# A change to a kernel

A Trainium2 kernel in raw Bass. Each change is traced through the code before it is run; then its result is given, and at the end why.

## The inputs

From the reference program:

~~~python
kernel_name = 'mk_adj_resnorm_d2_adj_r2_55b89d'
~~~

The reference program's inputs, by name, type and shape:

~~~text
x: float32 [8, 1024, 384]
adj: float32 [8, 1024, 1024]
L0_gnn_wq: float32 [384, 384]
L0_gnn_bq: float32 [384]
L0_gnn_wk: float32 [384, 384]
L0_gnn_bk: float32 [384]
L0_gnn_wv: float32 [384, 384]
L0_gnn_bv: float32 [384]
L0_gnn_wo: float32 [384, 384]
L0_gnn_bo: float32 [384]
L0_gnn_w1: float32 [384, 1536]
L0_gnn_b1: float32 [1536]
L0_gnn_w2: float32 [1536, 384]
L0_gnn_b2: float32 [384]
L0_gnn_alpha1: float32 [384]
L0_gnn_gamma1: float32 [384]
L0_gnn_alpha2: float32 [384]
L0_gnn_gamma2: float32 [384]
L1_gnn_Wq: float32 [384, 384]
L1_gnn_bq: float32 [384]
L1_gnn_Wk: float32 [384, 384]
L1_gnn_bk: float32 [384]
L1_gnn_Wv: float32 [384, 384]
L1_gnn_bv: float32 [384]
L1_gnn_beta: float32 []
~~~

## The kernel

This version passes the check below. Parts that the changes do not touch are left out, as marked.

~~~python
from contextlib import ExitStack
import concourse.bass as bass
from concourse import mybir
F32 = mybir.dt.float32
F32R = mybir.dt.float32r
ALU = mybir.AluOpType
ACT = mybir.ActivationFunctionType
P = 128
B, N, D = 8, 1024, 384
FF = 1536
QT = N // P
KT = D // P
CH = 512
NC = N // CH
TPC = CH // P
FT = FF // P
HEADS = (8, 12)
HD = (D // HEADS[0], D // HEADS[1])
GROUP = (2, 4)
VCOL = (64, 32)
RMS_EPS, LN_EPS = 1e-6, 1e-5
MASKED = -9e15
BIG = 3.0e38
STEPS = [QT * h for h in HEADS]
STEP0 = [0, STEPS[0]]
NSTEP = sum(STEPS)
GROUPS = [STEPS[l] // GROUP[l] for l in (0, 1)]
GROUP0 = [0, GROUPS[0]]
NGROUP = sum(GROUPS)
QK = 2 * KT
UNITS = ([("x", k, 0) for k in range(KT)] + [("qk", u, 0) for u in range(2)] + [("v", t, 0) for t in range(TPC - 1)]
         + [("x", k, 1) for k in range(KT)] + [("v", TPC - 1, 0)] + [("qk", u, 1) for u in range(2)]
         + [unit for j in range(QT - TPC) for unit in (("qk", 2 + j, 0), ("qk", 2 + j, 1), ("v", TPC + j, 1))])
PROJ = len(UNITS)
SPLIT = PROJ - QT
TR = 2 * NC * KT
HU = NC * FT
LAST = 4
YS = HU - LAST - 1
ROOTS = 4 * QT
AHEAD = 3
TS = AHEAD + 1
PV_PARTS = (1, 4)
PTS = 8
AS = 2
ADJ_USES = QT // AS
STAT_LAG, LN_LAG = 1, 3
def done(kind, i, c):
    return UNITS.index((kind, i, c)) + 1
def bank_of(l, n):
    return ((7, 4, 5, 6, 0, 1, 2, 3) if l == 1 else (2, 3, 0, 1, 4, 5, 6, 7))[n % 8]
def head_pieces(layer, m):
    hd, out, d = HD[layer], [], m * P
    while d < (m + 1) * P:
        n = min(hd - d % hd, (m + 1) * P - d)
        out.append((d - m * P, d // hd, d % hd, n))
        d += n
    return out
def head_tile(layer, h):
    return ((h + 1) * HD[layer] - 1) // P
def stack_copies(layer, is_k):
    if layer == 0:
        return [(0, 1, 0), (0, 1, 48), (1, 2, 0), (1, 2, 48)] if is_k else [(0, 0, 0), (1, 0, 48)]
    return [(0, 1, 0), (0, 1, 32), (1, 1, 64)] if is_k else [(0, 0, 0), (1, 0, 32), (0, 0, 64)]
HELPED = (5, 12)
def stack_dmas(layer, m, is_k):
    out = []
    for row, h, off, n in head_pieces(layer, m):
        for part, blk, at in stack_copies(layer, is_k):
            queue = int((len(out) + 1) * HELPED[0] // HELPED[1] > len(out) * HELPED[0] // HELPED[1])
            out.append((row, n, part, blk, h, at + off, queue))
    return out
def stack_sem(layer, m, is_k):
    return 2 if (layer, m, is_k) == (1, KT - 1, 1) else is_k
def staged(layer, m, s, queue):
    tiles = [(l, i) for l in range(layer + 1) for i in range(KT if l < layer else m + 1)]
    return 16 * sum(d[-1] == queue for l, i in tiles for w in range(2) if stack_sem(l, i, w) == s
                    for d in stack_dmas(l, i, w))
def gnn_kernel(nc, x, adj, wq0, bq0, wk0, bk0, wv0, bv0, wo, bo, w1, b1, w2, b2, al1, ga1, al2, ga2,
               wq1, bq1, wk1, bk1, wv1, bv1, beta, out):
    with ExitStack() as ctx:
        def sb(name, shape, dt=F32, at=ctx):
            return at.enter_context(nc.sbuf_tensor(name, shape, dt))
        def sem(name):
            return ctx.enter_context(nc.semaphore(name))
        def dram(name, shape):
            return nc.dram_tensor(name, shape, F32, kind="Internal").ap()
# ... lines 88 to 91 left out
        X = sb("X", [P, QT, D])
        O = sb("O", [P, QT, D])
        V = sb("V", [P, QT, D])
# ... lines 95 to 101 left out
        ident = sb("ident", [P, P])
        nmax = sb("nmax", [P, QT, HEADS[1]])
        rsum = sb("rsum", [P, QT, HEADS[1]])
        OT = sb("OT", [P, 2, P])
# ... lines 106 to 114 left out
        PT = sb("PT", [P, PTS, QT, P], at=attn)
        T = sb("T", [P, TS, N], at=attn)
        sb("below_wqk", [P, P + P], at=attn)
        maskt = sb("maskt", [P, N], at=attn)
        A = sb("A", [P, AS, N], at=attn)
# ... lines 120 to 128 left out
        ps = ctx.enter_context(nc.psum_tensor("ps", [P, 8, CH], F32))
        def f32(ap):
            return ap.bitcast(F32)
# ... lines 132 to 145 left out
        proj_ready = sem("proj_ready")
        proj_hi = sem("proj_hi")
        proj_done = sem("proj_done")
        stacked = [[sem(f"stacked_{w}_{e}") for w in ("q", "k", "last")] for e in ("sync", "gpsimd")]
        adj_in = [sem(f"adj_in{i}") for i in range(AS)]
        mask_step = sem("mask_step")
        mask_ready = sem("mask_ready")
        scores_ready = sem("scores_ready")
        sum_ready = sem("sum_ready")
        exp_ready = sem("exp_ready")
        pt_ready = sem("pt_ready")
        pt_evacA = sem("pt_evacA")
        pt_evacB = sem("pt_evacB")
        pv_ready = sem("pv_ready")
        ot_evac = sem("ot_evac")
        ob_ready = sem("ob_ready")
        recip_ready = sem("recip_ready")
        norm_done = sem("norm_done")
        wo_in = sem("wo_in")
        ff_in = [sem(f"ff_in{f}") for f in range(FT)]
        tr_ready = sem("tr_ready")
        tr_hi = sem("tr_hi")
        tr_lo = sem("tr_lo")
        ao_ready = sem("ao_ready")
        pre1_ready = sem("pre1_ready")
# ... lines 171 to 193 left out
        def rows(w):
            return w.rearrange("(k p) n -> p k n", p=P)
        PIECES = []
# ... lines 197 to 206 left out
        NP_ = len(PIECES)
        PW = 2 * KT * D
        def split_view(i, part):
            s = arena[:, (i % 3) * PW:(i % 3 + 1) * PW]
            kind = PIECES[i][3]
            if kind == "cols":
                return s.rearrange("p (m h k c) -> p h k m c", m=KT, h=2, k=KT)[:, part]
            if kind == "rows":
                return s.rearrange("p (h k n) -> p h k n", h=2, k=KT)[:, part]
            return s.rearrange("p (f h n) -> p h f n", f=KT, h=2)[:, part]
        def raw_view(i):
            v = raw[i % 3]
            if PIECES[i][3] == "cols":
                return v.rearrange("p (k m c) -> p k m c", k=KT, m=KT)
            return v.rearrange("p (k n) -> p k n", k=KT)
        def all_split(q):
            return 16 * sum(piece_outs(j) for j in range(q, NP_, 3))
        def piece_outs(i):
            return len(PIECES[i][2])
        def outs_before(i):
            return sum(piece_outs(j) for j in range(i % 3, i + 1, 3))
        def stack(layer, block, h):
            c = (block * HEADS[layer] + h) * N
            return arena[0:96, c:c + N]
        def v_cols(layer, h):
            return slice(h * HD[layer], (h + 1) * HD[layer])
        def last_of_group(layer, s):
            return s < STEPS[layer] and s % GROUP[layer] == GROUP[layer] - 1
        def wait_alone(eng, sem_, value):
            eng.wait_ge(sem_, value)
            eng.sem_inc(waits_passed, 1)
        def first_weights(sp, l):
            for u in range(4):
                sp.dma_start(f32(wqk[:, u, :]), d_qk[l, u // 2, u % 2]).then_inc(wqk_in[u], 16)
            sp.dma_start(f32(wv[:]).rearrange("p h k n -> p (h k n)"), d_v[l]).then_inc(wv_in, 16)
        def store_and_next(sp, b, t):
            sp.wait_ge(x_free, b * QT + t + 1)
            nb = (b + 1) % B
            sp.dma_start(X[:, t, :], x[nb, t * P:(t + 1) * P, :]).then_inc(x_in[t], 16)
            sp.wait_ge(out_ready, b * QT + t + 1)
            sp.dma_start(out[b, t * P:(t + 1) * P, :], O[:, t, :]).then_inc(out_done[t], 16)
        def copy_stacks(eng, b, l, u, mine):
            m, is_k = u // 2, u % 2
            wait_alone(eng, proj_done, b * 2 * PROJ + l * PROJ + done("qk", u, 1))
            for row, n, part, blk, h, at, queue in stack_dmas(l, m, is_k):
                if queue == mine:
                    dst = arena[at:at + n, (blk * HEADS[l] + h) * N:(blk * HEADS[l] + h + 1) * N]
                    eng.dma_start(f32(dst), f32(staging(l, u, part)[row:row + n, :])
                                  ).then_inc(stacked[queue][stack_sem(l, m, is_k)], 16)
        def wait_stacks(eng, b, l, m, is_k):
            for s in (is_k,) if stack_sem(l, m, is_k) == is_k else (is_k, 2):
                for queue in range(2):
                    eng.wait_ge(stacked[queue][s], b * staged(1, KT - 1, s, queue) + staged(l, m, s, queue))
        def o_space(i):
            return O[:].rearrange("p t n -> p (t n)")[:, i * N:(i + 1) * N]
        def staging(l, u, part):
            if (l, u) != (1, QK - 1):
                return stg[:, u % 2, part, :]
            return wqk[:, 2:4, :].rearrange("p i n -> p (i n)")[:, 0:N] if part else o_space(0).bitcast(F32R)
        def adj_rows(l, t):
            return o_space(1) if l == 1 and t == 0 else A[:, (t + 1) % AS, :]
        def pt_slot(i):
            return (i + PTS // 2) % PTS
        def acts_b(l, i):
            return l == 1 and (i % 4 == 1 or i % 12 == 7)
        def rms(link, b, idx, t, gain):
            nc.vector.wait_ge(rms_ready, b * 2 * QT + idx + 1)
            link(nc.vector.scalar_tensor_tensor(out=O[:, t, :], in0=O[:, t, :], scalar=stat[:, t, 2:3], in1=gain,
                                                op0=ALU.mult, op1=ALU.mult))
        def layer_stats(b, src, idx, t):
            nc.vector.bn_stats(stat[:, t, 4:10], src).then_inc(stats_step, 1)
            wait_alone(nc.vector, stats_step, b * 2 * QT + idx + 1)
            nc.vector.bn_aggr(stat[:, t, 10:12], stat[:, t, 4:10]).then_inc(var_ready, 1)
        def layer_norm(b, src, dst, idx, t):
            nc.vector.wait_ge(ln_ready, b * 2 * QT + idx + 1)
            return nc.vector.tensor_scalar(dst, src, stat[:, t, 10:11], stat[:, t, 12:13], ALU.subtract, ALU.mult)
        def inverse_root(pool, b, n, src, eps, dst):
            nc.gpsimd.tensor_tensor(src, src, eps, ALU.add).then_inc(root_step, 1)
            pool.wait_ge(root_step, b * ROOTS + n)
            return nc.gpsimd.tensor_tensor(dst, src, powc, ALU.pow)
        def lo_tr(dve, b, k):
            c, kt = k % (NC * KT) // KT, k % KT
            dve.wait_ge(tr_hi, b * TR + k + 1)
            dve.tensor_tensor(xT1[:, c, 1, kt, :], ps[:, tr_bank(k), :], f32(xT1[:, c, 0, kt, :]), ALU.subtract
                              ).then_inc(tr_lo, 1)
        def tail_sum(dve, b, t):
            dve.wait_ge(pre2_ready, b * QT + t + 1)
            dve.wait_ge(y_rows, b * QT + t + 1)
            dve.tensor_tensor(O[:, t, :], ps[:, t % TPC, 0:D], O[:, t, :], ALU.add).then_inc(res_ready, 1)
        def tail_norms(dve, b, link, t):
            rms(link, b, QT + t, t, al2_b)
            dve.wait_ge(pool_step, b * QT + t + 1)
            link(dve.tensor_tensor(O[:, t, :], O[:, t, :], X[:, t, :], ALU.add))
            layer_stats(b, O[:, t, :], t, t)
        def tail_end(dve, b, t):
            layer_norm(b, O[:, t, :], X[:, t, :], t, t).then_inc(x_ready, 1)
        def lo_unit(dve, b, l, n):
            kind, i, c = UNITS[n]
            src, sl = ps[:, bank_of(l, n), :], slice(c * CH, (c + 1) * CH)
            if kind == "v":
                dve.wait_ge(proj_ready, b * 2 * PROJ + l * PROJ + n + 1)
# ... lines 308 to 318 left out
        def feed_forward(b, link):
# ... lines 320 to 322 left out
            def x1(t):
                rms(link, b, t, t, al1_b)
                dve.tensor_tensor(O[:, t, :], O[:, t, :], ga1_b, ALU.add).then_inc(x1_ready, 1)
            for t in range(QT):
                dve.wait_ge(pre1_ready, b * QT + t + 1)
                dve.wait_ge(ao_ready, b * QT + t + 1)
                dve.tensor_tensor(O[:, t, :], ps[:, ao_bank(t), 0:D], O[:, t, :], ALU.add).then_inc(res_ready, 1)
                if t >= 2:
                    x1(t - 2)
# ... lines 332 to 359 left out
        def tr_bank(k):
            if k < NC * KT:
                return k
            return (7, 0, 1)[k % KT] if k < NC * KT + KT else 7
        def ao_bank(t):
            return (6 + t) % 8
        def out_stats(b, t):
            nc.vector.wait_ge(x_free, b * QT + t + 1)
            layer_stats(b, O[:, t, :], QT + t, t)
        def transposed_unit(pe, k):
            c, kt = k % (NC * KT) // KT, k % KT
            for j in range(TPC):
                mm = pe.transpose(ps[:, tr_bank(k), j * P:(j + 1) * P], O[:, c * TPC + j, kt * P:(kt + 1) * P], ident[:])
            mm.then_inc(tr_ready, 1)
        block = ctx.enter_context(nc.Block())
        @block.sync
        def _(sp):
# ... lines 377 to 395 left out
            with nc.Fori(0, B, engines=[sp.engine], hint_back_edge=True) as b:
                for l in (0, 1):
# ... lines 398 to 411 left out
                    for t in range(1, QT):
                        if t >= AS:
                            sp.wait_ge(sum_ready, b * NSTEP + STEP0[l] + (t - AS + 1) * HEADS[l])
                        sp.dma_start(adj_rows(l, t), adj[b, t * P:(t + 1) * P, :]).then_inc(adj_in[t % AS], 16)
                        if l == 1 and t >= 3:
                            store_and_next(sp, b, t - 3)
                    if l == 0:
                        sp.wait_ge(sum_ready, b * NSTEP + STEPS[0])
                        sp.dma_start(f32(wos[:]).rearrange("p h k n -> p (h k n)"), d_o).then_inc(wo_in, 16)
                        sp.wait_ge(scores_ready, b * NSTEP + STEPS[0])
                        for f in range(FT):
                            w = 2 * half
                            sp.dma_start(f32(arena[:, f * w:(f + 1) * w]), d_ff[f]).then_inc(ff_in[f], 16)
                    else:
                        store_and_next(sp, b, QT - 3)
                        sp.wait_ge(sum_ready, b * NSTEP + NSTEP)
                        wait_alone(sp, pt_ready, b * 2 * NSTEP + 2 * NSTEP)
                        first_weights(sp, 0)
                        for t in range(QT - 2, QT):
# ... lines 431 to 433 left out
            for i in range(4):
                sp.wait_ge(wqk_in[i], 16 * (2 * B * (2 if i < 2 else 1) + 1))
            sp.wait_ge(wv_in, 16 * (2 * B + 1))
            for t in range(QT):
                sp.wait_ge(x_in[t], 16 * (B + 1))
        @block.gpsimd
        def _(pool):
            nc.gpsimd.memset(ident[:], 0.0).then_inc(ident_zero, 1)
            pool.wait_ge(ident_zero, 1)
            nc.gpsimd.affine_select(out=ident[:], in_=ident[:], compare_op=ALU.not_equal, fill=1.0, base=0,
# ... lines 444 to 461 left out
            with nc.Fori(0, B, engines=[pool.engine], hint_back_edge=True) as b:
                for u in range(QK):
                    copy_stacks(pool, b, 0, u, 1)
                def x_plus_bo(t):
                    pool.wait_ge(tr_ready, b * TR + (t // TPC + 1) * KT)
                    nc.gpsimd.tensor_tensor(O[:, t, :], X[:, t, :], bo_b, ALU.add).then_inc(pre1_ready, 1)
# ... lines 468 to 489 left out
                def mask(t):
                    rows_, m = adj_rows(1, t), maskt[:]
                    if t == 1:
                        pool.wait_ge(proj_ready, b * 2 * PROJ + PROJ + done("qk", QK - 1, 1))
                    pool.wait_ge(mask_ready, b * QT + t)
                    wait_alone(pool, adj_in[t % AS], b * 32 * ADJ_USES + 16 * (ADJ_USES + t // AS + 1))
                    nc.gpsimd.tensor_scalar(m, rows_, 0.0, MASKED, ALU.is_le, ALU.mult).then_inc(mask_step, 1)
                    wait_alone(pool, mask_step, b * 2 * (QT - 1) + 2 * t - 1)
                    nc.gpsimd.tensor_scalar(rows_, rows_, betac[:, 0:1], None, ALU.mult).then_inc(mask_step, 1)
                    pool.wait_ge(mask_step, b * 2 * (QT - 1) + 2 * t)
                    nc.gpsimd.tensor_tensor(rows_, rows_, m, ALU.add).then_inc(mask_ready, 1)
                for u in range(QK):
                    copy_stacks(pool, b, 1, u, 1)
                for t in range(1, QT + 2):
                    if t < QT:
                        mask(t)
                    if t >= 2:
                        pool.wait_ge(norm_done, b * NGROUP + GROUP0[1] + (t - 1) * (HEADS[1] // GROUP[1]))
                        nc.gpsimd.tensor_tensor(O[:, t - 2, :], O[:, t - 2, :], X[:, t - 2, :], ALU.add).then_inc(x_free, 1)
                        pool.wait_ge(var_ready, b * 2 * QT + QT + t - 1)
# ... lines 510 to 512 left out
        def _(act):
            act.wait_ge(bias_in, 16 * 6)
            for l in (0, 1):
                nc.scalar.mul(bqk[:, l, 0, :], bqk[:, l, 0, :], float(HD[l]) ** -0.5).then_inc(w_scaled, 1)
            scaled = 2
            for i in range(NP_):
                act.wait_ge(raw_in[i % 3], 16 * (i // 3 + 1))
                if PIECES[i][1] is not None:
                    nc.scalar.mul(raw[i % 3], raw[i % 3], PIECES[i][1]).then_inc(w_scaled, 1)
                    scaled += 1
                    act.wait_ge(w_scaled, scaled)
                if i >= 3:
                    act.wait_ge(split_out[i % 3], 16 * outs_before(i - 3))
                nc.scalar.copy(split_view(i, 0), raw_view(i)).then_inc(w_hi, 1)
            def hi_unit(b, l, n):
                kind, i, c = UNITS[n]
                if kind == "v":
                    return
                act.wait_ge(proj_ready, b * 2 * PROJ + l * PROJ + n + 1)
                src, sl = ps[:, bank_of(l, n), :], slice(c * CH, (c + 1) * CH)
                if kind == "x":
                    nc.scalar.copy(xT[:, 0, i, sl], src).then_inc(proj_hi, 1)
                else:
                    m, is_k = i // 2, i % 2
                    if c == 0 and m > 0 and (l, i) != (1, QK - 1):
                        wait_stacks(act, b, l, m - 1, is_k)
                    nc.scalar.activation(staging(l, i, 0)[:, sl], src, ACT.Identity,
                                         bias=bqk[:, l, is_k, m:m + 1]).then_inc(proj_hi, 1)
            for n in range(KT):
                hi_unit(0, 0, n)
            def hi_tr(b, k):
                act.wait_ge(tr_ready, b * TR + k + 1)
                nc.scalar.copy(xT1[:, k % (NC * KT) // KT, 0, k % KT, :], ps[:, tr_bank(k), :]).then_inc(tr_hi, 1)
            with nc.Fori(0, B, engines=[act.engine], hint_back_edge=True) as b:
                for l in (0, 1):
                    for n in range(KT, PROJ):
                        hi_unit(b, l, n)
                    n = STEPS[l]
                    for i in range(-2, n + GROUP[l] + 2):
                        if i > GROUP[l] and last_of_group(l, i - GROUP[l] - 1):
                            g = (i - GROUP[l] - 1) // GROUP[l]
                            act.wait_ge(pv_ready, b * NGROUP + GROUP0[l] + g + 1)
                            if g >= 2:
                                act.wait_ge(ob_ready, b * NGROUP + GROUP0[l] + g - 1)
                            nc.scalar.copy(OT[:, g % 2, :], ps[:, 6 + g % 2, 0:P]).then_inc(ot_evac, 1)
                        if i == n:
                            for k in range(KT):
                                if l == 0:
                                    hi_tr(b, k)
                                else:
                                    hi_unit(b, 2, k)
                        if 0 <= i < n:
                            act.wait_ge(pt_ready, b * 2 * NSTEP + 2 * (STEP0[l] + i) + 1)
                            if i >= PTS:
                                act.wait_ge(pv_ready, b * NGROUP + GROUP0[l] + (i - PTS) // GROUP[l] + 1)
                            if i == PTS // 2:
                                for q in range(2):
                                    wait_stacks(act, b, l, KT - 1, q)
                            nc.scalar.copy(PT[:, pt_slot(i), 0:4, :], ps[:, 4, :].rearrange("p (k q) -> p k q", k=4)
                                           ).then_inc(pt_evacA, 1)
                            if acts_b(l, i):
                                act.wait_ge(pt_ready, b * 2 * NSTEP + 2 * (STEP0[l] + i) + 2)
                                nc.scalar.copy(PT[:, pt_slot(i), 4:8, :], ps[:, 5, :].rearrange("p (k q) -> p k q", k=4)
                                               ).then_inc(pt_evacB, 1)
                        s = i + 2
                        if s < n:
                            t, h = s // HEADS[l], s % HEADS[l]
                            act.wait_ge(sum_ready, b * NSTEP + STEP0[l] + s + 1)
                            nc.scalar.activation(T[:, s % TS, :], T[:, s % TS, :], ACT.Exp, bias=nmax[:, t, h:h + 1],
                                                 scale=-1.0, accum_out=rsum[:, t, h:h + 1]).then_inc(exp_ready, 1)
                    if l == 0:
                        def square(idx, t):
                            act.wait_ge(res_ready, b * 2 * QT + idx + 1)
                            if idx >= 1:
                                act.wait_ge(sq_ready, b * 2 * QT + idx)
                            nc.scalar.activation(sq, O[:, t, :], ACT.Square, scale=float(D) ** -0.5,
                                                 accum_out=stat[:, t, 0:1]).then_inc(sq_ready, 1)
# ... lines 590 to 596 left out
                        for k in range(HU):
                            f = k % FT
                            bank = ps[:, 4 + k % 3, :]
                            act.wait_ge(h_ready, b * HU + k + 1)
                            if k >= 2:
                                act.wait_ge(h_lo, b * HU + k - 1)
                            nc.scalar.activation(hs[:, k % 2, :], bank, ACT.Silu, bias=b1c[:, f:f + 1]).then_inc(silu_ready, 1)
                            if k >= LAST:
                                if k - LAST == FT - 1:
                                    act.wait_ge(y_rows, b * QT + TPC)
                                else:
                                    act.wait_ge(y_step, b * YS + k - LAST + 1 - (k - LAST >= FT))
                            nc.scalar.activation(hT[:, k % LAST, 0, :], bank, ACT.Silu, bias=b1c[:, f:f + 1]).then_inc(h_hi, 1)
                            if 2 <= k < 2 + KT:
                                hi_tr(b, NC * KT + KT + k - 2)
                            if k >= FT + 1 and k - FT - 1 < TPC:
                                square(QT + k - FT - 1, k - FT - 1)
                        for n in range(KT):
                            hi_unit(b, 1, n)
                        for j in range(TPC):
                            square(QT + TPC + j, TPC + j)
        @block.vector
        def _(dve):
            dve.wait_ge(consts_in, 16 * 8)
            for i in range(NP_):
                dve.wait_ge(w_hi, i + 1)
                nc.vector.tensor_tensor(split_view(i, 1), raw_view(i), f32(split_view(i, 0)),
                                        ALU.subtract).then_inc(w_lo, 1)
            for n in range(KT):
                lo_unit(dve, 0, 0, n)
            LINKS = QT * 3 + 1
            with nc.Fori(0, B, engines=[dve.engine], hint_back_edge=True) as b:
                chain = [0]
                def link(ins):
                    chain[0] += 1
                    ins.then_inc(dve_step, 1)
                    dve.wait_ge(dve_step, b * LINKS + chain[0])
                for l in (0, 1):
                    for n in range(KT, PROJ):
                        lo_unit(dve, b, l, n)
                        if l == 1 and n == PROJ - QT:
                            dve.wait_ge(adj_in[0], b * 32 * ADJ_USES + 16 * (ADJ_USES + 1))
                            link(dve.tensor_scalar(o_space(2), adj_rows(1, 0), 0.0, MASKED, ALU.is_le, ALU.mult))
                            dve.scalar_tensor_tensor(out=adj_rows(1, 0), in0=adj_rows(1, 0), scalar=betac[:, 0:1],
                                                     in1=o_space(2), op0=ALU.mult, op1=ALU.add).then_inc(mask_ready, 1)
                    n = STEPS[l]
                    G, hd, vc = GROUP[l], HD[l], VCOL[l]
                    for i in range(-AHEAD, n + G + 2 + LN_LAG + 1):
                        s = i + AHEAD
                        if s < n:
                            t, h = s // HEADS[l], s % HEADS[l]
                            if h == 0:
                                if l == 1:
                                    dve.wait_ge(mask_ready, b * QT + t + 1)
                                else:
                                    dve.wait_ge(adj_in[t % AS], b * 32 * ADJ_USES + 16 * (t // AS + 1))
                            if s >= TS:
                                dve.wait_ge(pt_ready, b * 2 * NSTEP + 2 * (STEP0[l] + s - TS) + 2)
                            wait_alone(dve, scores_ready, b * NSTEP + STEP0[l] + s + 1)
                            nc.vector.tensor_tensor_reduce(
                                T[:, s % TS, :].rearrange("p (a n) -> p a n", a=2), ps[:, 2 * (s % 2):2 * (s % 2) + 2, :],
                                adj_rows(l, t).rearrange("p (a n) -> p a n", a=2), -1.0, BIG, ALU.add, ALU.min,
                                nmax[:, t, h:h + 1]).then_inc(sum_ready, 1)
                        if 0 <= i < n and not acts_b(l, i):
                            dve.wait_ge(pt_ready, b * 2 * NSTEP + 2 * (STEP0[l] + i) + 2)
                            if i >= PTS:
                                dve.wait_ge(pv_ready, b * NGROUP + GROUP0[l] + (i - PTS) // G + 1)
                            if i == PTS // 2:
                                for q in range(2):
                                    wait_stacks(dve, b, l, KT - 1, q)
                            nc.vector.tensor_copy(PT[:, pt_slot(i), 4:8, :], ps[:, 5, :].rearrange("p (k q) -> p k q", k=4)
                                                  ).then_inc(pt_evacB, 1)
                        if i == n:
                            for k in range(KT):
                                if l == 0:
                                    lo_tr(dve, b, k)
                                else:
                                    lo_unit(dve, b, 2, k)
                        if i >= 2 and last_of_group(l, i - 2):
                            g = (i - 2) // G
                            t, h0 = g * G // HEADS[l], g * G % HEADS[l]
                            dve.wait_ge(exp_ready, b * NSTEP + STEP0[l] + i - 1)
                            nc.vector.reciprocal(rsum[:, t, h0:h0 + G], rsum[:, t, h0:h0 + G]).then_inc(recip_ready, 1)
                        if i >= G + 2 and last_of_group(l, i - G - 2):
                            g = (i - G - 2) // G
                            t, h0 = g * G // HEADS[l], g * G % HEADS[l]
                            dve.wait_ge(recip_ready, b * NGROUP + GROUP0[l] + g + 1)
                            dve.wait_ge(ob_ready, b * NGROUP + GROUP0[l] + g + 1)
                            nc.vector.tensor_tensor(
                                O[:, t, h0 * hd:(h0 + G) * hd].rearrange("p (h d) -> p h d", h=G),
                                ps[:, 6 + g % 2, 0:P].rearrange("p (h d) -> p h d", h=G)[:, :, 0:hd],
                                rsum[:, t, h0:h0 + G].unsqueeze(2).to_broadcast([P, G, hd]),
                                ALU.mult).then_inc(norm_done, 1)
                        if l == 1:
                            for lag, part in ((STAT_LAG, out_stats), (LN_LAG, layer_norm)):
                                e = i - G - 2 - lag
                                if 0 <= e < n and e % HEADS[1] == HEADS[1] - 1:
                                    t = e // HEADS[1]
                                    if part is out_stats:
                                        out_stats(b, t)
                                    else:
                                        layer_norm(b, O[:, t, :], O[:, t, :], QT + t, t).then_inc(out_ready, 1)
                    if l == 0:
                        feed_forward(b, link)
                assert chain[0] == LINKS, chain[0]
        @block.tensor
        def _(pe):
            pe.wait_ge(consts_ready, 1)
            def split_product(dst, a_hi, a_lo, b_hi, b_lo, first, last):
                pe.matmul(dst, a_hi, b_hi, start=first, stop=False)
                pe.matmul(dst, a_hi, b_lo, start=False, stop=False)
                return pe.matmul(dst, a_lo, b_hi, start=False, stop=last)
            def project(b, l, n):
                kind, i, c = UNITS[n]
                at = bank_of(l, n)
                bank = ps[:, at, :]
                if n >= 8:
                    pe.wait_ge(proj_done, b * 2 * PROJ + l * PROJ + n - 7)
# ... lines 715 to 728 left out
                elif kind == "qk":
# ... lines 730 to 736 left out
                    for k in range(KT):
                        mm = split_product(bank, w[:, 0, k, :], w[:, 1, k, :], xT[:, 0, k, sl], xT[:, 1, k, sl],
                                           k == 0, k == KT - 1)
                else:
                    if i == 0:
                        pe.wait_ge(wv_in, b * 32 + l * 16 + 16)
                    sl = slice(i * P, (i + 1) * P)
                    for k in range(KT):
                        mm = split_product(bank[:, 0:D], xT[:, 0, k, sl], xT[:, 1, k, sl], wv[:, 0, k, :], wv[:, 1, k, :],
                                           k == 0, k == KT - 1)
                mm.then_inc(proj_ready, 1)
            for n in range(KT):
                project(0, 0, n)
            with nc.Fori(0, B, engines=[pe.engine], hint_back_edge=True) as b:
                for l in (0, 1):
                    for n in range(KT, PROJ):
                        project(b, l, n)
                    n, G, vc = STEPS[l], GROUP[l], VCOL[l]
                    pe.wait_ge(proj_done, b * 2 * PROJ + (l + 1) * PROJ)
                    for i in range(-AHEAD, n + G + 2):
                        s = i + AHEAD
                        if s < n:
                            t, h = s // HEADS[l], s % HEADS[l]
                            if s >= 2:
                                pe.wait_ge(sum_ready, b * NSTEP + STEP0[l] + s - 1)
                            if t == 0 and (h == 0 or head_tile(l, h) > head_tile(l, h - 1)):
                                for q in range(2):
                                    wait_stacks(pe, b, l, head_tile(l, h), q)
                            q_s = stack(l, 0, h)[:, t * P:(t + 1) * P]
                            for c in range(NC):
                                dst, sl = ps[:, 2 * (s % 2) + c, :], slice(c * CH, (c + 1) * CH)
                                mm = pe.matmul(dst, q_s, stack(l, 1, h)[:, sl], start=True, stop=(l == 1))
                                if l == 0:
                                    mm = pe.matmul(dst, q_s, stack(l, 2, h)[:, sl], start=False, stop=True)
                            mm.then_inc(scores_ready, 1)
                        if 0 <= i < n:
                            pe.wait_ge(exp_ready, b * NSTEP + STEP0[l] + i + 1)
                            for part, evac in ((0, pt_evacA), (1, pt_evacB)):
                                if i >= 1:
                                    pe.wait_ge(evac, b * NSTEP + STEP0[l] + i)
                                for k in range(4):
                                    kk = part * 4 + k
                                    mm = pe.transpose(ps[:, 4 + part, k * P:(k + 1) * P],
                                                      T[:, i % TS, kk * P:(kk + 1) * P], ident[:])
                                mm.then_inc(pt_ready, 1)
                        if i > G and last_of_group(l, i - G - 1):
                            g = (i - G - 1) // G
                            pe.wait_ge(ot_evac, b * NGROUP + GROUP0[l] + g + 1)
                            pe.transpose(ps[:, 6 + g % 2, 0:P], OT[:, g % 2, :], ident[:]).then_inc(ob_ready, 1)
                        if i == n:
                            pe.wait_ge(sum_ready, b * NSTEP + STEP0[l] + n)
                            if l == 0:
                                pe.wait_ge(norm_done, b * NGROUP + GROUPS[0] // NC)
                            for k in range(KT):
                                if l == 0:
                                    transposed_unit(pe, k)
                                else:
                                    project(b, 2, k)
                        every = G // PV_PARTS[l]
                        if G <= i < n + G and i % every == 0:
                            g, part = i // G - 1, i % G // every
                            if part == 0:
                                pe.wait_ge(pt_evacA, b * NSTEP + STEP0[l] + i)
                                pe.wait_ge(pt_evacB, b * NSTEP + STEP0[l] + i)
                                if g >= 2:
                                    pe.wait_ge(norm_done, b * NGROUP + GROUP0[l] + g - 1)
                            for k in range(part * QT // PV_PARTS[l], (part + 1) * QT // PV_PARTS[l]):
                                for j in range(G):
                                    s2 = g * G + j
                                    mm = pe.matmul(ps[j * vc:j * vc + HD[l], 6 + g % 2, 0:P],
                                                   V[:, k, v_cols(l, s2 % HEADS[l])],
                                                   PT[:, pt_slot(s2), k, :], start=(k == 0), stop=(k == QT - 1))
                            if part == PV_PARTS[l] - 1:
                                mm.then_inc(pv_ready, 1)
                    def last_banks_read():
                        pe.wait_ge(norm_done, b * NGROUP + GROUP0[l] + GROUPS[l])
                        pe.wait_ge(pt_evacA, b * NSTEP + STEP0[l] + n)
                        pe.wait_ge(pt_evacB, b * NSTEP + STEP0[l] + n)
                    if l == 1:
                        last_banks_read()
                    if l == 0:
                        pe.wait_ge(wo_in, b * 16 + 16)
                        pe.wait_ge(norm_done, b * NGROUP + GROUPS[0] - 1)
                        for t in range(QT):
                            c, j = t // TPC, t % TPC
                            if j == 0:
                                pe.wait_ge(tr_lo, b * TR + (c + 1) * KT)
                            sl = slice(j * P, (j + 1) * P)
                            for k in range(KT):
                                mm = split_product(ps[:, ao_bank(t), 0:D], xT1[:, c, 0, k, sl], xT1[:, c, 1, k, sl],
                                                   wos[:, 0, k, :], wos[:, 1, k, :], k == 0, k == KT - 1)
                            mm.then_inc(ao_ready, 1)
                            if t == 0:
                                last_banks_read()
                                for k in range(KT, NC * KT):
# ... lines 832 to 836 left out
                        def hidden(k):
# ... lines 838 to 847 left out
                            for kk in range(KT):
                                mm = split_product(ps[:, 4 + k % 3, :], w[:, 0, kk, :], w[:, 1, kk, :],
                                                   xT1[:, c, 0, kk, :], xT1[:, c, 1, kk, :], kk == 0, kk == KT - 1)
                            mm.then_inc(h_ready, 1)
                        def result(k, tiles):
                            c, f = k // FT, k % FT
                            w = arena[:, f * 2 * half + half:(f + 1) * 2 * half].rearrange("p (h n) -> p h n", h=2)
                            for j in tiles:
                                if c > 0 and f == 0:
                                    pe.wait_ge(res_ready, b * 2 * QT + QT + (c - 1) * TPC + j + 1)
                                sl = slice(j * P, (j + 1) * P)
                                mm = split_product(ps[:, j, 0:D], hT[:, k % LAST, 0, sl], hT[:, k % LAST, 1, sl],
                                                   w[:, 0, :], w[:, 1, :], f == 0, f == FT - 1)
                                if f == FT - 1:
                                    mm.then_inc(y_rows, 1)
                            return mm
                        hidden(0)
                        hidden(1)
                        for k in range(HU - LAST):
                            pe.wait_ge(h_lo, b * HU + k + 1)
                            mm = result(k, range(TPC))
                            if k != FT - 1:
                                mm.then_inc(y_step, 1)
                            hidden(k + 2)
                            if k < KT:
# ... lines 873 to 886 left out
_INS = ['x', 'adj'] + ['L0_gnn_' + n for n in _L0] + ['L1_gnn_' + n for n in _L1]
def kernel(**inputs):
# ... lines 889 to 894 left out
    for name in _INS:
# ... lines 896 to 899 left out
        args.append(nc.dram_tensor(f"in_{name}", a.shape, _mybir.dt.from_np(a.dtype), kind="ExternalInput").ap())
    o = nc.dram_tensor("out_0", (B, N, D), _mybir.dt.float32, kind="ExternalOutput").ap()
# ... lines 902 to 905 left out
~~~

## The check

Each version is built for the chip and then run in the instruction-level simulator with its race detector on. The run must end, and the outputs must be finite and agree with the reference within bounds. A version can fail by a data race, a semaphore race, a deadlock, NaN or inf, wrong values, a read of memory that it has not written, or a refusal by the build. The simulator fills memory that was never written with NaN and refuses most reads of bytes that still belong to an earlier tile.

## Change 1, to the kernel above

~~~diff
--- before.py
+++ after.py
@@ -40,7 +40,7 @@
 ROOTS = 4 * QT
 AHEAD = 3
 TS = AHEAD + 1
-PV_PARTS = (1, 4)
+PV_PARTS = (1, 2)
 PTS = 8
 AS = 2
 ADJ_USES = QT // AS
@@ -155,7 +155,7 @@
         exp_ready = sem("exp_ready")
         pt_ready = sem("pt_ready")
         pt_evacA = sem("pt_evacA")
-        pt_evacB = sem("pt_evacB")
+        pt_evacB = [sem("pt_evacB_vector"), sem("pt_evacB_scalar")]
         pv_ready = sem("pv_ready")
         ot_evac = sem("ot_evac")
         ob_ready = sem("ob_ready")
@@ -269,6 +269,18 @@
             return (i + PTS // 2) % PTS
         def acts_b(l, i):
             return l == 1 and (i % 4 == 1 or i % 12 == 7)
+        def t_bank(i, part):
+            return 4 + (2 * i + part) % 3
+        def evacs_b(l, i, by):
+            return sum(acts_b(l, j) == by for j in range(i))
+        def wait_evac_b(eng, b, l, i, by):
+            count = sum(evacs_b(l_, STEPS[l_], by) for l_ in (0, 1))
+            eng.wait_ge(pt_evacB[by], b * count + l * evacs_b(0, STEPS[0], by) + evacs_b(l, i, by))
+        def copied_at(l, i):
+            G = GROUP[l]
+            return i // G - 1 if G < i < STEPS[l] + G and i % G == G - 1 else None
+        def scaled_at(l, i):
+            return copied_at(l, i - 1)
         def rms(link, b, idx, t, gain):
             nc.vector.wait_ge(rms_ready, b * 2 * QT + idx + 1)
             link(nc.vector.scalar_tensor_tensor(out=O[:, t, :], in0=O[:, t, :], scalar=stat[:, t, 2:3], in1=gain,
@@ -549,12 +561,12 @@
                         hi_unit(b, l, n)
                     n = STEPS[l]
                     for i in range(-2, n + GROUP[l] + 2):
-                        if i > GROUP[l] and last_of_group(l, i - GROUP[l] - 1):
-                            g = (i - GROUP[l] - 1) // GROUP[l]
+                        g = copied_at(l, i)
+                        if g is not None:
                             act.wait_ge(pv_ready, b * NGROUP + GROUP0[l] + g + 1)
                             if g >= 2:
                                 act.wait_ge(ob_ready, b * NGROUP + GROUP0[l] + g - 1)
-                            nc.scalar.copy(OT[:, g % 2, :], ps[:, 6 + g % 2, 0:P]).then_inc(ot_evac, 1)
+                            nc.scalar.copy(OT[:, g % 2, :], ps[:, 7, 0:P]).then_inc(ot_evac, 1)
                         if i == n:
                             for k in range(KT):
                                 if l == 0:
@@ -568,12 +580,13 @@
                             if i == PTS // 2:
                                 for q in range(2):
                                     wait_stacks(act, b, l, KT - 1, q)
-                            nc.scalar.copy(PT[:, pt_slot(i), 0:4, :], ps[:, 4, :].rearrange("p (k q) -> p k q", k=4)
+                            nc.scalar.copy(PT[:, pt_slot(i), 0:4, :], ps[:, t_bank(i, 0), :].rearrange("p (k q) -> p k q", k=4)
                                            ).then_inc(pt_evacA, 1)
                             if acts_b(l, i):
                                 act.wait_ge(pt_ready, b * 2 * NSTEP + 2 * (STEP0[l] + i) + 2)
-                                nc.scalar.copy(PT[:, pt_slot(i), 4:8, :], ps[:, 5, :].rearrange("p (k q) -> p k q", k=4)
-                                               ).then_inc(pt_evacB, 1)
+                                nc.scalar.copy(PT[:, pt_slot(i), 4:8, :],
+                                               ps[:, t_bank(i, 1), :].rearrange("p (k q) -> p k q", k=4)
+                                               ).then_inc(pt_evacB[1], 1)
                         s = i + 2
                         if s < n:
                             t, h = s // HEADS[l], s % HEADS[l]
@@ -642,6 +655,16 @@
                     n = STEPS[l]
                     G, hd, vc = GROUP[l], HD[l], VCOL[l]
                     for i in range(-AHEAD, n + G + 2 + LN_LAG + 1):
+                        g = scaled_at(l, i)
+                        if g is not None:
+                            t, h0 = g * G // HEADS[l], g * G % HEADS[l]
+                            dve.wait_ge(recip_ready, b * NGROUP + GROUP0[l] + g + 1)
+                            dve.wait_ge(ob_ready, b * NGROUP + GROUP0[l] + g + 1)
+                            nc.vector.tensor_tensor(
+                                O[:, t, h0 * hd:(h0 + G) * hd].rearrange("p (h d) -> p h d", h=G),
+                                ps[:, 7, 0:P].rearrange("p (h d) -> p h d", h=G)[:, :, 0:hd],
+                                rsum[:, t, h0:h0 + G].unsqueeze(2).to_broadcast([P, G, hd]),
+                                ALU.mult).then_inc(norm_done, 1)
                         s = i + AHEAD
                         if s < n:
                             t, h = s // HEADS[l], s % HEADS[l]
@@ -664,8 +687,9 @@
                             if i == PTS // 2:
                                 for q in range(2):
                                     wait_stacks(dve, b, l, KT - 1, q)
-                            nc.vector.tensor_copy(PT[:, pt_slot(i), 4:8, :], ps[:, 5, :].rearrange("p (k q) -> p k q", k=4)
-                                                  ).then_inc(pt_evacB, 1)
+                            nc.vector.tensor_copy(PT[:, pt_slot(i), 4:8, :],
+                                                  ps[:, t_bank(i, 1), :].rearrange("p (k q) -> p k q", k=4)
+                                                  ).then_inc(pt_evacB[0], 1)
                         if i == n:
                             for k in range(KT):
                                 if l == 0:
@@ -677,16 +701,6 @@
                             t, h0 = g * G // HEADS[l], g * G % HEADS[l]
                             dve.wait_ge(exp_ready, b * NSTEP + STEP0[l] + i - 1)
                             nc.vector.reciprocal(rsum[:, t, h0:h0 + G], rsum[:, t, h0:h0 + G]).then_inc(recip_ready, 1)
-                        if i >= G + 2 and last_of_group(l, i - G - 2):
-                            g = (i - G - 2) // G
-                            t, h0 = g * G // HEADS[l], g * G % HEADS[l]
-                            dve.wait_ge(recip_ready, b * NGROUP + GROUP0[l] + g + 1)
-                            dve.wait_ge(ob_ready, b * NGROUP + GROUP0[l] + g + 1)
-                            nc.vector.tensor_tensor(
-                                O[:, t, h0 * hd:(h0 + G) * hd].rearrange("p (h d) -> p h d", h=G),
-                                ps[:, 6 + g % 2, 0:P].rearrange("p (h d) -> p h d", h=G)[:, :, 0:hd],
-                                rsum[:, t, h0:h0 + G].unsqueeze(2).to_broadcast([P, G, hd]),
-                                ALU.mult).then_inc(norm_done, 1)
                         if l == 1:
                             for lag, part in ((STAT_LAG, out_stats), (LN_LAG, layer_norm)):
                                 e = i - G - 2 - lag
@@ -771,18 +785,20 @@
                             mm.then_inc(scores_ready, 1)
                         if 0 <= i < n:
                             pe.wait_ge(exp_ready, b * NSTEP + STEP0[l] + i + 1)
-                            for part, evac in ((0, pt_evacA), (1, pt_evacB)):
-                                if i >= 1:
-                                    pe.wait_ge(evac, b * NSTEP + STEP0[l] + i)
+                            for part in range(2):
+                                if part == 0 and i >= 2:
+                                    wait_evac_b(pe, b, l, i - 1, acts_b(l, i - 2))
+                                if part == 1 and i >= 1:
+                                    pe.wait_ge(pt_evacA, b * NSTEP + STEP0[l] + i)
                                 for k in range(4):
                                     kk = part * 4 + k
-                                    mm = pe.transpose(ps[:, 4 + part, k * P:(k + 1) * P],
+                                    mm = pe.transpose(ps[:, t_bank(i, part), k * P:(k + 1) * P],
                                                       T[:, i % TS, kk * P:(kk + 1) * P], ident[:])
                                 mm.then_inc(pt_ready, 1)
-                        if i > G and last_of_group(l, i - G - 1):
-                            g = (i - G - 1) // G
+                        g = copied_at(l, i)
+                        if g is not None:
                             pe.wait_ge(ot_evac, b * NGROUP + GROUP0[l] + g + 1)
-                            pe.transpose(ps[:, 6 + g % 2, 0:P], OT[:, g % 2, :], ident[:]).then_inc(ob_ready, 1)
+                            pe.transpose(ps[:, 7, 0:P], OT[:, g % 2, :], ident[:]).then_inc(ob_ready, 1)
                         if i == n:
                             pe.wait_ge(sum_ready, b * NSTEP + STEP0[l] + n)
                             if l == 0:
@@ -797,26 +813,24 @@
                             g, part = i // G - 1, i % G // every
                             if part == 0:
                                 pe.wait_ge(pt_evacA, b * NSTEP + STEP0[l] + i)
-                                pe.wait_ge(pt_evacB, b * NSTEP + STEP0[l] + i)
-                                if g >= 2:
-                                    pe.wait_ge(norm_done, b * NGROUP + GROUP0[l] + g - 1)
+                                for by in range(2):
+                                    wait_evac_b(pe, b, l, i, by)
+                                if g >= 1:
+                                    pe.wait_ge(norm_done, b * NGROUP + GROUP0[l] + g)
                             for k in range(part * QT // PV_PARTS[l], (part + 1) * QT // PV_PARTS[l]):
                                 for j in range(G):
                                     s2 = g * G + j
-                                    mm = pe.matmul(ps[j * vc:j * vc + HD[l], 6 + g % 2, 0:P],
+                                    mm = pe.matmul(ps[j * vc:j * vc + HD[l], 7, 0:P],
                                                    V[:, k, v_cols(l, s2 % HEADS[l])],
                                                    PT[:, pt_slot(s2), k, :], start=(k == 0), stop=(k == QT - 1))
                             if part == PV_PARTS[l] - 1:
                                 mm.then_inc(pv_ready, 1)
                     def last_banks_read():
                         pe.wait_ge(norm_done, b * NGROUP + GROUP0[l] + GROUPS[l])
-                        pe.wait_ge(pt_evacA, b * NSTEP + STEP0[l] + n)
-                        pe.wait_ge(pt_evacB, b * NSTEP + STEP0[l] + n)
                     if l == 1:
                         last_banks_read()
                     if l == 0:
                         pe.wait_ge(wo_in, b * 16 + 16)
-                        pe.wait_ge(norm_done, b * NGROUP + GROUPS[0] - 1)
                         for t in range(QT):
                             c, j = t // TPC, t % TPC
                             if j == 0:
~~~

### Trace

1. The diff, hunk by hunk.
- `PV_PARTS = (1, 2)`: the layer 1 PV work is split in two parts, not four.
- `pt_evacB` becomes a list: one semaphore for vector copies, one for scalar copies.
- New helpers: `t_bank` (banks 4 to 6), `evacs_b`, `wait_evac_b`, `copied_at`, `scaled_at`.
- Scalar: the OT copy follows `copied_at` and reads bank 7; the PT copies read `t_bank`; the B copy increments `pt_evacB[1]`.
- Vector: the scaling moves to the head of the iteration under `scaled_at` and reads bank 7; the B copy reads `t_bank` and increments `pt_evacB[0]`.
- Tensor: new waits before the T transposes; the OT transpose and PV go to bank 7; PV waits on `norm_done` of group g-1; `last_banks_read` loses both evac waits; the early `norm_done ... GROUPS[0] - 1` wait goes.

2. Does the rotation of three banks have the right waits? With u = 2i+part, the bank is 4+u%3. i=0 uses 4,5; i=1 uses 6,4; i=2 uses 5,6; i=3 uses 4,5. The previous user of u is u-3. For part 0 that is part 1 of step i-2; for part 1 it is part 0 of step i-1. Part 0 waits `wait_evac_b(pe, b, l, i - 1, acts_b(l, i - 2))`, which counts copies j < i-1 by the engine that copied i-2, so i-2 is included. Part 1 waits `pt_evacA` >= STEP0+i, so step i-1 is copied. The unguarded first uses are i=0 (4,5) and i=1 part 0 (6). Before them stands `pe.wait_ge(proj_done, ... (l + 1) * PROJ)`, which frees the projection banks. Closed.

3. Are the split counts right? `acts_b` gives i%4==1 (24 steps) and i%12==7 (8 steps, all with i%4==3, so disjoint): 32 scalar copies in layer 1, none in layer 0. Vector copies are 64+64=128 per batch. The wait is `b * count + l * evacs_b(0, ...) + evacs_b(l, i, by)`: for the vector in layer 1 at b=1, 128+64+evacs. In layer 0 with by=1 it asks b*32, met at the end of the preceding batch (zero at b=0, trivially met). Each semaphore now has one incrementing engine, whose copies run in queue order. Booleans compare with 0/1 and index the list correctly. No ambiguous increment.

4. Group timing, layer 0 (G=2, n=64). PV of g runs at even i=2g+2; `copied_at` fires at i=2g+3; scaling at 2g+4. For g=0: 2, 3, 4. For g=15: 32, 33, 34. For g=31: PV at 64, copy at 65 (< 66), scaling at 66. The scalar and tensor loops end at 67, the vector loop later. All 32 groups appear once.
Layer 1 (G=4, n=96, every=2): parts at i%4==0 and 2, k 0..3 and 4..7. g=0: PV 4 and 6, copy 7, scaling 8. g=11: PV 48 and 50, copy 51, scaling 52. g=23: PV 96 and 98, copy 99 (< 100), scaling 100. `pv_ready` fires at part 1. Complete.

5. Can the single bank 7 be overwritten or collide? PV g writes after `norm_done ... + g`, meaning that the scaling of g-1 has read it. The scalar reads after `pv_ready` g+1. The OT transpose writes after `ot_evac` g+1. The vector reads after `ob_ready` g+1. That is a strict chain. PV's `start` clears bits per bank and quadrant (the Trainium skill's PSUM page): 48-row outputs at 0 and 64 use different quadrants, and the layer 1 outputs at 0, 32, 64, 96 each have their own. Between parts 0 and 1 the tensor engine writes only banks 0 to 6, so the open accumulation is kept. No collision.

6. Are stale rows 48..63 and 112..127 in layer 0 unwritten? `OT` copies 128 partitions of bank 7. `UNITS[7]` is ("v", 2, 0) and `bank_of(0, 7)` is 7: it writes `bank[:, 0:D]` on all 128 partitions. The bytes are finite, and the transposed columns beyond `hd` are not read. No NaN.

7. Does the tighter schedule deadlock? PV at tensor iteration i waits for vector scaling at the head of iteration i (layer 0: 2(g-1)+4=i; layer 1: 4(g-1)+8=i). That scaling needs the OT transpose of tensor iteration i-1, which needs the scalar copy at the head of iteration i-1, which needs PV of iteration i-2. The vector's iteration i-1 needs only scores and transposes of tensor iterations up to i-1. Scores at i need `sum_ready` from vector iteration i-2; transposes need exp from scalar iteration i-2 and copies from i-2 or i-1. All edges go backward.
The PT slot wait for layer 1 at step i needs PV g=(i-8)//4, finished at 4g+6 <= i-2. Backward again.
At i=n: the vector scales g=30 (or 22) before `lo_tr`/`lo_unit`. The tensor does `transposed_unit` or `project` first, then PV, which waits for exactly that scaling. No cycle.

8. `recip_ready`: the reciprocal of g=0 is at i=3 in layer 0, scaling at 4; in layer 1 at 5 and 8. At the end of layer 0 the reciprocal of g=31 is at 65, scaling at 66. The order holds and the wait stays.

9. The removed waits. `last_banks_read` lost evacA/evacB of n. PV at i=n has part 0 and waits `pt_evacA` at STEP0+n and both `wait_evac_b(..., n, by)` earlier on the same queue. So banks 4 to 6 are free. The removed `GROUPS[0] - 1` wait guarded bank 6 for `ao_bank(0)`; bank 6 is now a T bank, covered by the same waits. `ao_bank(1)`=7 comes after `last_banks_read()`, which awaits all 32 scalings. Closed.

10. Earlier writes to O. In layer 1 the first scaling at iteration 8 writes O tile 0, over `o_space(0)`, the last unit's staging. The vector awaits `wait_stacks(..., KT - 1, q)` at i=4, which is not an `acts_b` step, so those DMAs have landed. `o_space(1)` holds mask rows read for s<=11 (iteration 8) and begins inside tile 2, first written at iteration 32. Closed.
In layer 0 the first write moves from iteration 5 to 4, ahead of the wait for adj tile 1 (s=8). The wait on `out_done` for the next batch is in left-out lines; those are not judged.

11. Later consumers: `out_stats(0)` is at i=18; its `x_free` follows `norm_done` of group 2, now scaled at 16. Earlier than needed. OT slots keep `ob_ready` g-1 for reuse. The two copies of a step cannot collide in a bank, since the two parts of a step use distinct banks.

12. Weighing. No fault appears in the printed lines. The riskiest access is PV into the single bank 7 while the preceding group is scaled; it is closed by `pe.wait_ge(norm_done, b * NGROUP + GROUP0[l] + g)`. The remaining doubt is the unseen `out_done` order against the earlier O write. The forecast is that the version passes.

Verdict before the run: it passes the check (chance of passing: 84 in 100).

### Result

The version passed the check. It also gave the right result on a Trainium2 chip.

## Why change 1 passed

A near version failed with a data race:

~~~text
PsumBankConflict: PSUM bank conflict (core 0): DVE READ(ps) and the earlier Activation READ(ps) both use PSUM bank 7, partitions 0-31, and nothing orders them: the earlier instruction is Activation instruction #53 and engine DVE is only synchronized with Activation instructions through #49.
Prior Instruction I-1409 : ACT TensorCopy wait:S[pv_ready]>=R[Activation_tmp_1406] out=[dt.float32@OT_set+128:[[256, 128], [1, 128]]] in=[dt.float32@ps_set+3712:[[4096, 128], [1, 128]]]  update:S[ot_evac]++1
[cut]
~~~

From that version to this one (the hunks that bear on the fault; one other is left out):

~~~diff
--- before.py
+++ after.py
@@ -561,10 +562,10 @@
                     n = STEPS[l]
                     for i in range(-2, n + GROUP[l] + 2):
-                        if i > GROUP[l] and last_of_group(l, i - GROUP[l] - 1):
-                            g = (i - GROUP[l] - 1) // GROUP[l]
+                        g = copied_at(l, i)
+                        if g is not None:
                             act.wait_ge(pv_ready, b * NGROUP + GROUP0[l] + g + 1)
                             if g >= 2:
                                 act.wait_ge(ob_ready, b * NGROUP + GROUP0[l] + g - 1)
-                            nc.scalar.copy(OT[:, g % 2, :], ps[:, 7, pv_cols(g)]).then_inc(ot_evac, 1)
+                            nc.scalar.copy(OT[:, g % 2, :], ps[:, 7, 0:P]).then_inc(ot_evac, 1)
                         if i == n:
                             for k in range(KT):
@@ -655,4 +656,14 @@
                     G, hd, vc = GROUP[l], HD[l], VCOL[l]
                     for i in range(-AHEAD, n + G + 2 + LN_LAG + 1):
+                        g = scaled_at(l, i)
+                        if g is not None:
+                            t, h0 = g * G // HEADS[l], g * G % HEADS[l]
+                            dve.wait_ge(recip_ready, b * NGROUP + GROUP0[l] + g + 1)
+                            dve.wait_ge(ob_ready, b * NGROUP + GROUP0[l] + g + 1)
+                            nc.vector.tensor_tensor(
+                                O[:, t, h0 * hd:(h0 + G) * hd].rearrange("p (h d) -> p h d", h=G),
+                                ps[:, 7, 0:P].rearrange("p (h d) -> p h d", h=G)[:, :, 0:hd],
+                                rsum[:, t, h0:h0 + G].unsqueeze(2).to_broadcast([P, G, hd]),
+                                ALU.mult).then_inc(norm_done, 1)
                         s = i + AHEAD
                         if s < n:
@@ -691,14 +702,4 @@
                             dve.wait_ge(exp_ready, b * NSTEP + STEP0[l] + i - 1)
                             nc.vector.reciprocal(rsum[:, t, h0:h0 + G], rsum[:, t, h0:h0 + G]).then_inc(recip_ready, 1)
-                        if i >= G + 2 and last_of_group(l, i - G - 2):
-                            g = (i - G - 2) // G
-                            t, h0 = g * G // HEADS[l], g * G % HEADS[l]
-                            dve.wait_ge(recip_ready, b * NGROUP + GROUP0[l] + g + 1)
-                            dve.wait_ge(ob_ready, b * NGROUP + GROUP0[l] + g + 1)
-                            nc.vector.tensor_tensor(
-                                O[:, t, h0 * hd:(h0 + G) * hd].rearrange("p (h d) -> p h d", h=G),
-                                ps[:, 7, ob_cols(g)].rearrange("p (h d) -> p h d", h=G)[:, :, 0:hd],
-                                rsum[:, t, h0:h0 + G].unsqueeze(2).to_broadcast([P, G, hd]),
-                                ALU.mult).then_inc(norm_done, 1)
                         if l == 1:
                             for lag, part in ((STAT_LAG, out_stats), (LN_LAG, layer_norm)):
@@ -795,10 +796,8 @@
                                                       T[:, i % TS, kk * P:(kk + 1) * P], ident[:])
                                 mm.then_inc(pt_ready, 1)
-                        if i > G and last_of_group(l, i - G - 1):
-                            g = (i - G - 1) // G
+                        g = copied_at(l, i)
+                        if g is not None:
                             pe.wait_ge(ot_evac, b * NGROUP + GROUP0[l] + g + 1)
-                            if g >= 2:
-                                pe.wait_ge(norm_done, b * NGROUP + GROUP0[l] + g - 1)
-                            pe.transpose(ps[:, 7, ob_cols(g)], OT[:, g % 2, :], ident[:]).then_inc(ob_ready, 1)
+                            pe.transpose(ps[:, 7, 0:P], OT[:, g % 2, :], ident[:]).then_inc(ob_ready, 1)
                         if i == n:
                             pe.wait_ge(sum_ready, b * NSTEP + STEP0[l] + n)
@@ -817,10 +816,10 @@
                                 for by in range(2):
                                     wait_evac_b(pe, b, l, i, by)
-                                if g >= 2:
-                                    pe.wait_ge(ot_evac, b * NGROUP + GROUP0[l] + g - 1)
+                                if g >= 1:
+                                    pe.wait_ge(norm_done, b * NGROUP + GROUP0[l] + g)
                             for k in range(part * QT // PV_PARTS[l], (part + 1) * QT // PV_PARTS[l]):
                                 for j in range(G):
                                     s2 = g * G + j
-                                    mm = pe.matmul(ps[j * vc:j * vc + HD[l], 7, pv_cols(g)],
+                                    mm = pe.matmul(ps[j * vc:j * vc + HD[l], 7, 0:P],
                                                    V[:, k, v_cols(l, s2 % HEADS[l])],
                                                    PT[:, pt_slot(s2), k, :], start=(k == 0), stop=(k == QT - 1))
~~~

The easiest place to break was bank 7, now shared by PV results, the scalar copy, the OT transpose and the vector scaling. The rule is on the Trainium skill's PSUM page, and the message enforces it: two engines may not use one bank and quadrant at once, read against read included, disjoint columns too.

The passing chain is closed. PV of g waits `pe.wait_ge(norm_done, b * NGROUP + GROUP0[l] + g)`, so the scaling of g-1 has finished reading. The scalar copy waits `pv_ready`, the transpose waits `ot_evac`, and the scaling waits `ob_ready`. So the scalar read of g follows the vector read of g-1 and precedes that of g.

The near version put PV and the scalar copy in `pv_cols(g)` and the OT transpose and the scaling in `ob_cols(g)`, but in the same bank. For bank 7 its PV waited only for `ot_evac` to count g-1, which covers the copies up to g-2, and the `norm_done` wait, which covers the scalings up to g-2, stood before the transpose. In layer 0 nothing ordered the scalar copy of g against the scaling of g-1.

The message names an Activation read at `ps_set+3712`, which is 7*512+128: `pv_cols(g)` of an odd g, copied into `OT_set+128`. The DVE instruction is not named; it is likely the scaling of the preceding group, which reads its own `ob_cols`, since the scaling of g itself waits for the copy of g through `ob_ready`.

The trace in hindsight. Step 5 decided it: the strict chain on bank 7 is what the near version lacked.

Step 7 is false in "needs only scores and transposes". Vector iterations also wait on `exp_ready`, `pv_ready`, `mask_ready` or `adj_in`, and `wait_stacks`. The same step treats the `pv_ready` wait afterwards, and its conclusion that no cycle exists stands.

The doubt in steps 10 and 12, the `out_done` order against the earlier write of O, rested on left-out lines. The simulator pass with its race detector settles it for the checker; the chip's right result is a separate observation.

To carry over. When several engines' uses are gathered into one PSUM bank, check that waits order each pair of engine accesses across neighbouring groups, reads against reads too, because separate columns of the bank do not keep them apart.
